# A change to a kernel

A Trainium2 kernel in raw Bass. Each change is traced through the code before it is run; then its result is given, and at the end why.

## The inputs

The reference program's inputs, by name, type and shape:

~~~text
x: float32 [16, 512, 256]
adj: float32 [512, 512]
L0_gnn_Wq: float32 [256, 256]
L0_gnn_Wk: float32 [256, 256]
L0_gnn_Wv: float32 [256, 256]
L1_gnn_weight: float32 [256, 256]
L1_gnn_bias: float32 [256]
L2_gnn_w3_w: float32 [256, 512]
L2_gnn_w3_b: float32 [256]
L2_gnn_u3_w: float32 [256, 256]
L2_gnn_u3_b: float32 [256]
L2_gnn_w4_w: float32 [256, 512]
L2_gnn_w4_b: float32 [256]
L2_gnn_w5_w: float32 [256, 512]
L2_gnn_w5_b: float32 [256]
L2_gnn_u5_w: float32 [256, 256]
L2_gnn_u5_b: float32 [256]
L3_gnn_Wq: float32 [256, 256]
L3_gnn_bq: float32 [256]
L3_gnn_Wk: float32 [256, 256]
L3_gnn_bk: float32 [256]
L3_gnn_Wv: float32 [256, 256]
L3_gnn_bv: float32 [256]
L3_gnn_Wo: float32 [256, 256]
L3_gnn_bo: float32 [256]
~~~

## The kernel

This version passes the check below. Parts that the changes do not touch are left out, as marked.

~~~python
import numpy as np
from contextlib import ExitStack
import concourse.bass as bass
from concourse import mybir
F32 = mybir.dt.float32
F32R = mybir.dt.float32r
ALU = mybir.AluOpType
ACT = mybir.ActivationFunctionType
AX = mybir.AxisListType
P = 128
STEPS = 3
HEADS = 8
EPS = 1e-5
NEG = 1.0e9
def gnn_stack(nc, x, x_t, adj, wq0, wk0, wv0, w1, b1, w3, bw3, u3, bu3, w4, bw4, w5, bw5, u5, bu5,
              wq, bq, wk, bk, wv, bv, wo, bo, out):
    B, N, D = x.shape
    NT = N // P
    DT = D // P
    HD = D // HEADS
    UNIT = 2 * DT * N
    CHUNKS = 16
    TILES = 2 * CHUNKS
    RING = 10
    SLOTS = 6
# ... lines 26 to 29 left out
    with ExitStack() as ctx:
        def sb(name, shape, dt=F32):
            return ctx.enter_context(nc.sbuf_tensor(name, shape, dt))
        def sem(name):
            return ctx.enter_context(nc.semaphore(name))
# ... lines 35 to 38 left out
        W = {n: sb(f"W_{n}", [P, 2, DT, D], F32R) for n in wnames}
# ... lines 40 to 65 left out
        def fview(word, a, b):
            return fa[:, word:word + a * b].rearrange("p (a b) -> p a b", a=a)
        def rview(unit, a, b, units=1):
            return ra[:, unit * UNIT:(unit + units) * UNIT].rearrange("p (s a b) -> p s a b", a=a, b=b)
        def whole(unit):
            return ra[:, unit * UNIT:(unit + 1) * UNIT].rearrange("p (a b) -> p a b", a=NT)
        def f32(v):
            return v.bitcast(F32)
        H, L = 0, 1
        XNS = rview(0, NT, D)
        HTS = rview(1, DT, N)
        AB0 = rview(2, DT, N)
        AB1 = rview(3, DT, N)
        UB, RELH, RELL = HTS, whole(3), whole(2)
        SRC = rview(4, 4, N, units=2)
        OT = rview(4, DT, N)
        STK = rview(6, 2, N, units=2)
        X3T = rview(7, DT, N)
        SC = fview(0, RING, N)
        X4 = fview(0, NT, D)
        LATER = RING * N
        REL = fview(LATER, NT, N)
        hT = fview(LATER, DT, N)
        tr = thv = fview(LATER + DT * N, DT, N)
        XS = fview(LATER + DT * N, NT, D)
        tz = fview(LATER + 2 * DT * N, DT, N)
        XIN = fview(LATER + 2 * DT * N, NT, D)
        XT = fview(LATER + 3 * DT * N, DT, N)
        xg, x3 = xn[:, 0], xn[:, 1]
        ps = ctx.enter_context(nc.psum_tensor("ps", [P, 8, N], F32))
        PT_BANK, O_BANK = 6, 7
        QK_BANK = (6, 7, 4, 5)
        CHAIN_G, CHAIN_T, CHAIN_O = 2 * 6 + 2 + 8 * STEPS, 4, 4
        def pair(b):
            return ps[:, b:b + 2, :]
        def natural(b):
            return ps[:, b:b + 2, :].rearrange("p b (t d) -> p (b t) d", d=D)
        def half(c):
            return slice(2 * c, 2 * c + 2)
        adj_in = sem("adj_loaded"); w0_in = sem("layer_0_weights_loaded"); w2_in = sem("layer_2_weights_loaded")
        w3_in = sem("other_weights_loaded"); c_set = sem("setup_dve_chain")
        VIA_PSUM = ["g0", "wv0", "w4", "wd", "w5", "u3", "u5"]
        WT_BANK = [4, 5, 6, 7, 0, 1, 2]
        DIRECT = ["w1", "wk", "wv", "wo", "wq"]
        s_act = sem("setup_act"); s_dve = sem("setup_dve"); s_pe = sem("setup_pe"); s_pool = sem("setup_pool")
        NW, ND = len(VIA_PSUM), len(DIRECT)
# ... lines 112 to 149 left out
        def settle(eng, who):
            eng.sem_inc(gates[who], 1)
# ... lines 152 to 159 left out
        def passes(eng, body):
            body(0, None, None)
            body(1, 0, None)
            with eng.Fori(0, B - 2) as it:
                body(it + 2, it + 1, it)
            body(None, B - 1, B - 2)
            body(None, None, B - 1)
        @block.sync
        def _(sp):
            def rows(ap):
                return ap.rearrange("(t p) d -> p t d", p=P)
# ... lines 171 to 227 left out
            def xT_lo(b):
                gp.wait_ge(xT_h, b + 1)
                nc.gpsimd.tensor_tensor(HTS[:, L], XT, f32(HTS[:, H]), ALU.subtract).then_inc(xT_l, 1)
# ... lines 231 to 240 left out
            def split_x(i):
                gp.wait_ge(x_in, 16 * i + 16)
                if not (isinstance(i, int) and i == 0):
                    gp.wait_ge(a_ps, i * 6)
                settle(gp, "pool")
                nc.gpsimd.tensor_scalar(XNS[:, H], XIN, 1.0, 1.0, ALU.mult, ALU.mult).then_inc(xs_h, 1)
                gp.wait_ge(xs_h, i + 1)
                nc.gpsimd.tensor_tensor(XNS[:, L], XIN, f32(XNS[:, H]), ALU.subtract).then_inc(xs_l, 1)
            def rstd_of(k, b):
                for c in range(2):
                    gp.wait_ge(ln_v[k], b * 2 + (c + 1))
                    nc.gpsimd.tensor_tensor(rstd[:, k, half(c)], veps[:, k, half(c)], mhalf[:, 0:2],
                                            ALU.pow).then_inc(ln_r[k], 1)
            def probabilities(b, k):
                gp.wait_ge(ex, b * TILES + (2 * k + 2))
                nc.gpsimd.tensor_tensor(rsum[:, 2 * k:2 * k + 2], esum[:, 2 * k:2 * k + 2], mhalf[:, 4:6],
                                        ALU.pow).then_inc(rs_r, 1)
                gp.wait_ge(rs_r, b * CHUNKS + (k + 1))
                settle(gp, "pool")
                for u in range(2):
                    g = (2 * k + u) % RING
                    nc.gpsimd.tensor_scalar(SC[:, g], SC[:, g], rsum[:, 2 * k + u:2 * k + u + 1], 1.0,
                                            ALU.mult, ALU.mult).then_inc(nrm, 1)
            def squares(i):
                gp.wait_ge(sq_f, i + 1)
                for s in range(1, NT):
                    nc.gpsimd.tensor_tensor(REL[:, 0], REL[:, 0], REL[:, s], ALU.add).then_inc(sq_s, 1)
                    if s < NT - 1:
                        gp.wait_ge(sq_s, i * (NT - 1) + s)
            def add_row(x, row, signal):
                for s in range(NT):
                    ins = nc.gpsimd.tensor_tensor(x[:, s], x[:, s], row[:, :], ALU.add)
                ins.then_inc(signal, 1)
# ... lines 274 to 307 left out
        def _(act):
            copy = nc.scalar.copy
            def xT_hi(b):
                act.wait_ge(xt_in, 16 * b + 16)
                copy(HTS[:, H], XT).then_inc(xT_h, 1)
# ... lines 313 to 317 left out
                    xT_hi(0)
                act.wait_ge(s_pe, wt_ps + k + 1)
                copy(W[name][:, H], ps[:, WT_BANK[k], :].rearrange("p (a b) -> p a b", a=DT)).then_inc(s_act, 1)
            act.wait_ge(s_dve, adjT_l + NT)
            nc.scalar.activation(REL, f32(adjT[:, L]), ACT.Abs, accum_out=inexact[:, 0:1]).then_inc(s_act, 1)
            act.wait_ge(w3_in, 16 * W3_LOADS)
            for name in DIRECT:
                if name == "wq":
                    act.wait_ge(s_pool, wq_s + 1)
                copy(W[name][:, H], direct[name]).then_inc(s_act, 1)
            def body(i, t, o):
                first = isinstance(i, int) and i == 0
                def prob_copy(b, k, c):
                    if k >= SLOTS:
                        act.wait_ge(pv, b * 4 + ((k - SLOTS) // 4 + 1))
                    elif o is not None and k < 4:
                        act.wait_ge(pv, o * 4 + 4)
                    act.wait_ge(pt_ps, b * TILES + (2 * k + c + 1))
                    copy(pT[:, k % SLOTS, half(c)], ps[:, PT_BANK, :].rearrange("p (a b) -> p a b", a=2)).then_inc(pt_c, 1)
                def exponentials(k):
                    for s in (2 * k, 2 * k + 1):
                        act.wait_ge(ttr, t * TILES + (s + 1))
                        nc.scalar.activation(SC[:, s % RING], SC[:, s % RING], ACT.Exp, bias=nmax[:, s:s + 1],
                                             scale=-1.0, accum_out=esum[:, s:s + 1]).then_inc(ex, 1)
                def out_hi(b, gr):
                    act.wait_ge(pv, b * 4 + (2 * gr + 2))
                    copy(OT[:, H, gr], ps[:, O_BANK, :]).then_inc(ot_h, 1)
                def tiles_hi(dst, b, ready, signal):
                    for d in range(DT):
                        act.wait_ge(ready, i * 2 + (d + 1))
                        copy(dst[:, H, d], ps[:, b + d]).then_inc(signal, 1)
                def y_hi(d):
                    act.wait_ge(y_ps, i * 2 + (d + 1))
                    copy(AB0[:, H, d], ps[:, 2 + d]).then_inc(y_h, 1)
                def rel_hi(c):
                    act.wait_ge(rel_f, i * 2 + (c + 1))
                    copy(RELH[:, half(c)], REL[:, half(c)]).then_inc(rel_h, 1)
                if i is not None:
                    y_hi(0)
                if o is not None:
                    prob_copy(o, 15, 0)
                if i is not None:
                    y_hi(1)
                if o is not None:
                    prob_copy(o, 15, 1)
                if i is not None:
                    rel_hi(0)
                if o is not None:
                    out_hi(o, 1)
                if i is not None:
                    rel_hi(1)
                    act.wait_ge(rel_l, i * 2 + 2)
                    nc.scalar.activation(REL[:, :, :], REL[:, :, :], ACT.Square).then_inc(sq_f, 1)
                    tiles_hi(UB, 0, u_ps, u_h)
                if t is not None:
                    for d in range(DT):
                        act.wait_ge(x3_ps, t * 2 + (d + 1))
                        copy(X3T[:, H, d], ps[:, 4 + d]).then_inc(x3_h, 1)
                    for k in range(4):
                        act.wait_ge(qk_ps, t * 4 + (k + 1))
                        if isinstance(t, int) and t == 0:
                            act.wait_ge(s_dve, biases + 1)
                        nc.scalar.activation(SRC[:, k // 2, 2 * (k % 2)], ps[:, QK_BANK[k]], ACT.Identity,
                                             bias=cols[:, (BQ, BK)[k % 2], k // 2:k // 2 + 1]).then_inc(qk_h, 1)
                if i is not None:
                    for c in range(2):
                        act.wait_ge(x1s_f, i * 2 + (c + 1))
                        copy(XNS[:, H, half(c)], XS[:, half(c)]).then_inc(x1s_h, 1)
                    tiles_hi(AB0, 0, t_ps, t_h)
                if t is not None:
                    exponentials(0)
                    act.wait_ge(vv_ps, t + 1)
                    copy(vf[:, :, :], natural(6)).then_inc(vv_r, 1)
                    exponentials(1)
                if i is not None:
                    for c in range(2):
                        act.wait_ge(x2_r, i * 2 + (c + 1))
                        copy(XNS[:, H, half(c)], xg[:, half(c)]).then_inc(xn_h, 1)
                if t is not None:
                    prob_copy(t, 0, 0)
                    exponentials(2)
                    prob_copy(t, 0, 1)
                    prob_copy(t, 1, 0)
                if i is not None:
                    for d in range(DT):
                        act.wait_ge(hT_ps, i * 2 + (d + 1))
                        copy(hT[:, d], ps[:, 2 + d]).then_inc(h_c, 1)
                    for d in range(DT):
                        act.wait_ge(h_c, i * 2 + (d + 1))
                        copy(HTS[:, H, d], hT[:, d]).then_inc(hT_h, 1)
                if t is not None:
                    prob_copy(t, 1, 1)
                    exponentials(3)
                    prob_copy(t, 2, 0)
                for j in range(STEPS):
                    A, B_, C, E = [4 * (j + 1) + k for k in range(4)]
                    if i is not None:
                        m = i * 6 + 2 * j
                        for d in range(DT):
                            act.wait_ge(a_ps, m + (d + 1))
                            copy(AB0[:, H, d], ps[:, d]).then_inc(a_h, 1)
                    if t is not None:
                        if j == 0:
                            prob_copy(t, 2, 1)
                        prob_copy(t, A - 1, 0)
                        exponentials(A)
                    if i is not None:
                        for d in range(DT):
                            act.wait_ge(r_ps, m + (d + 1))
                            nc.scalar.activation(tr[:, d], ps[:, 2 + d], ACT.Tanh, bias=cols[:, BR, d:d + 1],
                                                 scale=0.5).then_inc(r_t, 1)
                    if t is not None:
                        prob_copy(t, A - 1, 1)
                        exponentials(B_)
                        prob_copy(t, A, 0)
                    if i is not None:
                        for d in range(DT):
                            act.wait_ge(z_ps, m + (d + 1))
                            nc.scalar.activation(tz[:, d], ps[:, 2 + d], ACT.Tanh, bias=cols[:, BZ, d:d + 1],
                                                 scale=0.5).then_inc(z_t, 1)
                    if t is not None:
                        prob_copy(t, A, 1)
                        if j == 2:
                            out_hi(t, 0)
                        exponentials(C)
                        prob_copy(t, B_, 0)
                    if i is not None:
                        for d in range(DT):
                            act.wait_ge(v_ps, m + (d + 1))
                            nc.scalar.activation(thv[:, d], ps[:, d], ACT.Tanh,
                                                 bias=cols[:, BH, d:d + 1]).then_inc(v_t, 1)
                    if t is not None:
                        prob_copy(t, B_, 1)
                        exponentials(E)
                    if i is not None:
                        if j < STEPS - 1:
                            for d in range(DT):
                                act.wait_ge(h_f, m + (d + 1))
                                copy(HTS[:, H, d], hT[:, d]).then_inc(hT_h, 1)
                            for c in range(2):
                                act.wait_ge(tp_ps, m + (c + 1))
                                copy(XNS[:, H, half(c)], natural(0)[:, half(c)]).then_inc(xn_h, 1)
                        else:
                            xT_hi(i + 1)
                    if t is not None:
                        prob_copy(t, C, 0)
                        prob_copy(t, C, 1)
            passes(act, body)
        @block.vector
        def _(dve):
            TT, STT, TS = nc.vector.tensor_tensor, nc.vector.scalar_tensor_tensor, nc.vector.tensor_scalar
            steps = [0]
            def prep(ins):
                steps[0] += 1
                ins.then_inc(c_set, 1)
            def settled():
                dve.wait_ge(c_set, steps[0])
            dve.wait_ge(adj_in, 16)
            prep(nc.vector.reduce_sum(dtmp[:, 0, :], adj_n[:, :, :], AX.X))
            settled()
            TS(dtmp[:, 1, :], dtmp[:, 0, :], 1.2e-38, None, ALU.max).then_inc(s_dve, 1)
            for s in range(NT):
                dve.wait_ge(s_act, adjT_h + s + 1)
                TT(adjT[:, L, s], ps[:, s, :], f32(adjT[:, H, s]), ALU.subtract).then_inc(s_dve, 1)
            dve.wait_ge(w2_in, 16 * 5)
            prep(TT(st4[:, :, 0:D], st4[:, :, 0:D], st4[:, :, D:2 * D], ALU.add))
            prep(TT(st3[:, :, 0:D], st3[:, :, 0:D], st3[:, :, D:2 * D], ALU.add))
            settled()
            dve.sem_inc(s_dve, 1)
            TT(st3[:, :, 0:D], st3[:, :, 0:D], st4[:, :, 0:D], ALU.subtract).then_inc(s_dve, 1)
            TT(st5[:, :, 0:D], st5[:, :, 0:D], st5[:, :, D:2 * D], ALU.add).then_inc(s_dve, 1)
            TS(stu5, stu5, 0.5, None, ALU.mult).then_inc(s_dve, 1)
            dve.wait_ge(s_pool, deg_r + 1)
            prep(TS(dtmp[:, 0, :], dtmp[:, 0, :], 0.0, None, ALU.is_gt))
            settled()
            prep(TT(dinv[:, :], dtmp[:, 0, :], dtmp[:, 2, :], ALU.mult))
            for k, name in enumerate(VIA_PSUM):
                dve.wait_ge(s_act, wt_h + k + 1)
                TT(W[name][:, L], ps[:, WT_BANK[k], :].rearrange("p (a b) -> p a b", a=DT), f32(W[name][:, H]),
                   ALU.subtract).then_inc(s_dve, 1)
            dve.wait_ge(s_act, lo_sum + 1)
            TS(inexact[:, 1:2], inexact[:, 0:1], 0.0, None, ALU.not_equal).then_inc(s_dve, 1)
            dve.wait_ge(s_pe, flag_ps + 1)
            nc.vector.tensor_copy(any_lo[:, :], ps[0:1, 4, 0:1]).then_inc(s_dve, 1)
            dve.wait_ge(w3_in, 16 * W3_LOADS)
            dve.wait_ge(s_pool, consts + 5)
            for d in range(DT):
                ins = TS(bvb[:, d, :], ident[:, :], 0.0, cols[:, BV, d:d + 1], ALU.mult, ALU.add)
            ins.then_inc(s_dve, 1)
            prep(TS(cols[:, BQ, :], cols[:, BQ, :], float(HD) ** -0.5, None, ALU.mult))
            prep(TT(cols[:, BZ, :], cols[:, BW3, :], cols[:, BU3, :], ALU.add))
            prep(TT(cols[:, BR, :], cols[:, BW4, :], cols[:, BU3, :], ALU.add))
            prep(TT(cols[:, BH, :], cols[:, BW5, :], cols[:, BU5, :], ALU.add))
            settled()
            prep(TS(cols[:, BZ, :], cols[:, BZ, :], 0.5, None, ALU.mult))
            prep(TS(cols[:, BR, :], cols[:, BR, :], 0.5, None, ALU.mult))
            settled()
            dve.wait_ge(s_pe, crow_ps + 1)
            TT(crow[:, :], crow[:, :], ps[:, 5, 0:D], ALU.add).then_inc(s_dve, 1)
            def body(i, t, o):
                first = isinstance(i, int) and i == 0
                count = {"g": 0, "t": 0, "o": 0}
                chains = {"g": (c_g, i, CHAIN_G), "t": (c_t, t, CHAIN_T), "o": (c_o, o, CHAIN_O)}
                def mark(which, ins):
                    count[which] += 1
                    ins.then_inc(chains[which][0], 1)
                    return count[which]
                def after(which, n):
                    s, b, per = chains[which]
                    dve.wait_ge(s, b * per + n)
                def stats_of(which, x, k, c):
                    for s in (2 * c, 2 * c + 1):
                        ins = nc.vector.bn_stats(stats[:, k, s, :], x[:, s, :])
                    return mark(which, ins)
                def aggregate(which, k, c, n):
                    after(which, n)
                    settle(dve, "dve")
                    for s in (2 * c, 2 * c + 1):
                        ins = nc.vector.bn_aggr(mv[:, k, s, :], stats[:, k, s, :])
                    return mark(which, ins)
                def variance(which, k, c, n):
                    after(which, n)
                    TS(veps[:, k, half(c)], mv[:, k, half(c), 1], EPS, None, ALU.add).then_inc(ln_v[k], 1)
                def normalize(dst, x, k, c, b, signal=None):
                    dve.wait_ge(ln_r[k], b * 2 + (c + 1))
                    for s in (2 * c, 2 * c + 1):
                        ins = TS(dst[:, s], x[:, s], mv[:, k, s, 0:1], rstd[:, k, s:s + 1], ALU.subtract, ALU.mult)
                    if signal is not None:
                        ins.then_inc(signal, 1)
                def statistics(which, x, k, sums):
                    marks = []
                    for c in range(2):
                        after(which, sums[c])
                        marks.append(stats_of(which, x, k, c))
                    marks = [aggregate(which, k, c, marks[c]) for c in range(2)]
                    for c in range(2):
                        variance(which, k, c, marks[c])
                def tile_lo(dst, b, d, ready, value, signal):
                    dve.wait_ge(ready, value)
                    TT(dst[:, L, d], ps[:, b + d], f32(dst[:, H, d]), ALU.subtract).then_inc(signal, 1)
                def out_lo(b, gr):
                    dve.wait_ge(ot_h, b * 2 + (gr + 1))
                    TT(OT[:, L, gr], ps[:, O_BANK, :], f32(OT[:, H, gr]), ALU.subtract).then_inc(ot_l, 1)
                def masked(k):
                    if k == 0 and o is not None:
                        dve.wait_ge(out_done, 16 * o + 16)
                    if k == 0 and isinstance(t, int) and t == 0:
                        dve.wait_ge(s_pool, mask_r + 1)
                    for u in range(2):
                        s = 2 * k + u
                        dve.wait_ge(sc_ps, t * TILES + (s + 1))
                        settle(dve, "dve")
                        nc.vector.tensor_tensor_reduce(
                            out=SC[:, s % RING], in0=ps[:, 4 + u], in1=mask[:, 2 * (k % 8 // 4) + u], scale=-1.0,
                            scalar=3.0e38, op0=ALU.add, op1=ALU.min, accum_out=nmax[:, s:s + 1]).then_inc(ttr, 1)
                def rel_of(c):
                    dve.wait_ge(s_ps, i * 2 + (c + 1))
                    TT(REL[:, half(c)], pair(2 * c), adj_n[:, half(c)], ALU.mult).then_inc(rel_f, 1)
                def rel_lo(c):
                    dve.wait_ge(s_ps, i * 2 + 2)
                    dve.wait_ge(rel_h, i * 2 + (c + 1))
                    TT(RELL[:, half(c)], REL[:, half(c)], f32(RELH[:, half(c)]), ALU.subtract).then_inc(rel_l, 1)
# ... lines 580 to 596 left out
                    rel_of(0)
                if o is not None:
                    out_lo(o, 1)
                if i is not None:
                    rel_of(1)
                    rel_lo(0)
                    rel_lo(1)
                if o is not None:
                    dve.wait_ge(yo_ps, o * 2 + 2)
                    dve.wait_ge(xc_r, o + 1)
                    TT(X4, natural(4), x3, ALU.add).then_inc(x4a, 1)
                if t is not None:
                    if o is not None:
                        dve.wait_ge(x4a, o + 1)
                    normalize(x3, xg, 2, 0, t)
                    normalize(x3, xg, 2, 1, t, x3_r)
                if i is not None:
                    tile_lo(UB, 0, 0, u_h, i * 2 + 1, u_l)
                    tile_lo(UB, 0, 1, u_h, i * 2 + 2, u_l)
                if t is not None:
                    for d in range(DT):
                        tile_lo(X3T, 4, d, x3_h, t * 2 + (d + 1), x3_l)
                if o is not None:
                    dve.wait_ge(x4a, o + 1)
                    n0, n1 = stats_of("o", X4, 3, 0), stats_of("o", X4, 3, 1)
                    n0, n1 = aggregate("o", 3, 0, n0), aggregate("o", 3, 1, n1)
                    variance("o", 3, 0, n0)
                    variance("o", 3, 1, n1)
                if i is not None:
                    dve.wait_ge(ssq_ps, i + 1)
                    nc.vector.tensor_copy(ssq[:, :], ps[:, 0, 0:NT]).then_inc(ssq_c, 1)
                if o is not None:
                    normalize(X4, X4, 3, 0, o)
                    normalize(X4, X4, 3, 1, o, x4_r)
                if i is not None:
                    dve.wait_ge(rn_r, i + 1)
                    if first:
                        dve.wait_ge(s_pool, wd_l + ND)
                    sums = []
                    for c in range(2):
                        dve.wait_ge(o_ps, i * 2 + (c + 1))
                        for s in (2 * c, 2 * c + 1):
                            ins = STT(xg[:, s], natural(2)[:, s], rnorm[:, s:s + 1], XIN[:, s], ALU.mult, ALU.add)
                        sums.append(mark("g", ins))
                    statistics("g", xg, 0, sums)
                def qk_lo(k):
                    dve.wait_ge(qk_h, t * 4 + (k + 1))
                    STT(SRC[:, k // 2, 2 * (k % 2) + L], ps[:, QK_BANK[k]], cols[:, (BQ, BK)[k % 2], k // 2:k // 2 + 1],
                        f32(SRC[:, k // 2, 2 * (k % 2)]), ALU.add, ALU.subtract).then_inc(qk_l, 1)
                if t is not None:
                    qk_lo(0)
                    qk_lo(1)
                if i is not None:
                    for c in range(2):
                        dve.wait_ge(ln_r[0], i * 2 + (c + 1))
                        n = mark("g", TT(rsd[:, half(c)], rstd[:, 0, half(c)], dinv[:, half(c)], ALU.mult))
                        after("g", n)
                        for s in (2 * c, 2 * c + 1):
                            ins = TS(XS[:, s], xg[:, s], mv[:, 0, s, 0:1], rsd[:, s:s + 1], ALU.subtract, ALU.mult)
                        ins.then_inc(x1s_f, 1)
                    for c in range(2):
                        dve.wait_ge(x1s_h, i * 2 + (c + 1))
                        TT(XNS[:, L, half(c)], XS[:, half(c)], f32(XNS[:, H, half(c)]), ALU.subtract).then_inc(x1s_l, 1)
                    normalize(xg, xg, 0, 0, i)
                    normalize(xg, xg, 0, 1, i, x1_r)
                if t is not None:
                    qk_lo(2)
                    qk_lo(3)
                if i is not None:
                    for d in range(DT):
                        tile_lo(AB0, 0, d, t_h, i * 2 + (d + 1), t_l)
                if t is not None:
                    masked(0)
                if i is not None:
                    dve.wait_ge(xb_r, i + 1)
                    sums = []
                    for c in range(2):
                        dve.wait_ge(o1_ps, i * 2 + (c + 1))
                        for s in (2 * c, 2 * c + 1):
                            ins = STT(xg[:, s], natural(2)[:, s], dinv[:, s:s + 1], xg[:, s], ALU.mult, ALU.add)
                        sums.append(mark("g", ins))
                    statistics("g", xg, 1, sums)
                if t is not None:
                    masked(1)
                if i is not None:
                    normalize(xg, xg, 1, 0, i, x2_r)
                    normalize(xg, xg, 1, 1, i, x2_r)
                    for c in range(2):
                        dve.wait_ge(xn_h, i * 6 + (c + 1))
                        TT(XNS[:, L, half(c)], xg[:, half(c)], f32(XNS[:, H, half(c)]), ALU.subtract).then_inc(xn_l, 1)
                if t is not None:
                    masked(2)
                    masked(3)
                if i is not None:
                    for d in range(DT):
                        dve.wait_ge(hT_h, i * 6 + (d + 1))
                        TT(HTS[:, L, d], hT[:, d], f32(HTS[:, H, d]), ALU.subtract).then_inc(hT_l, 1)
                for j in range(STEPS):
                    A, B_, C, E = [4 * (j + 1) + k for k in range(4)]
                    if i is not None:
                        m = i * 6 + 2 * j
                        for d in range(DT):
                            tile_lo(AB0, 0, d, a_h, m + (d + 1), a_l)
                    if t is not None:
                        masked(A)
                    if i is not None:
                        for d in range(DT):
                            dve.wait_ge(r_t, m + (d + 1))
                            after("g", mark("g", STT(tr[:, d], tr[:, d], 1.0, hT[:, d], ALU.add, ALU.mult)))
                            after("g", mark("g", nc.vector.tensor_copy(AB1[:, H, d], tr[:, d])))
                            TT(AB1[:, L, d], tr[:, d], f32(AB1[:, H, d]), ALU.subtract).then_inc(rh_l, 1)
                    if t is not None:
                        masked(B_)
                        if j == 2:
                            out_lo(t, 0)
                        masked(C)
                        masked(E)
                    if i is not None:
                        for d in range(DT):
                            dve.wait_ge(v_t, m + (d + 1))
                            after("g", mark("g", TT(thv[:, d], thv[:, d], hT[:, d], ALU.subtract)))
                            dve.wait_ge(z_t, m + (d + 1))
                            after("g", mark("g", STT(tz[:, d], tz[:, d], 1.0, thv[:, d], ALU.add, ALU.mult)))
                            STT(hT[:, d], tz[:, d], 0.5, hT[:, d], ALU.mult, ALU.add).then_inc(h_f, 1)
                        if j < STEPS - 1:
                            for d in range(DT):
                                dve.wait_ge(hT_h, m + (2 + d + 1))
                                TT(HTS[:, L, d], hT[:, d], f32(HTS[:, H, d]), ALU.subtract).then_inc(hT_l, 1)
                            for c in range(2):
                                dve.wait_ge(xn_h, m + (2 + c + 1))
                                TT(XNS[:, L, half(c)], natural(0)[:, half(c)], f32(XNS[:, H, half(c)]),
                                   ALU.subtract).then_inc(xn_l, 1)
                for which, (s, b, per) in chains.items():
                    assert b is None or count[which] == per, (which, count[which])
            passes(dve, body)
        @block.tensor
        def _(pe):
            mm = nc.tensor.matmul
            def mm3(dst, w_h, w_l, m_h, m_l, first, last, again=False):
                mm(dst, w_h, m_h, start=first, stop=False, skip_group_check=again)
                mm(dst, w_l, m_h, start=False, stop=False, skip_group_check=again)
                return mm(dst, w_h, m_l, start=False, stop=last, skip_group_check=again)
            def block_of(b, w, src, q, d, first, last, again=False):
                c = slice(q * P, (q + 1) * P)
                return mm3(ps[:, b + q, :], w[:, H, d, c], w[:, L, d, c], src[:, H, d], src[:, L, d],
                           first, last, again)
            def natural_tiles(b, src, w, c, signal):
                for s in (2 * c, 2 * c + 1):
                    cols_s = slice(s * P, (s + 1) * P)
                    for d in range(DT):
                        ins = mm3(natural(b)[:, s], src[:, H, d, cols_s], src[:, L, d, cols_s], w[:, H, d], w[:, L, d],
                                  d == 0, d == DT - 1)
                if signal is not None:
                    ins.then_inc(signal, 1)
                return ins
            def gather(xs, ready, value, signal):
                for c in range(2):
                    pe.wait_ge(ready, value + c)
                    for q in range(DT):
                        if c == 0 and q == 1:
                            pe.wait_ge(ready, value + 1)
                        for s in (2 * c, 2 * c + 1):
                            part = slice(q * P, (q + 1) * P)
                            mm(ps[:, q, :], xs[:, H, s, part], adjT[:, H, s], start=s == 0, stop=False)
                            if s < NT - 1:
                                mm(ps[:, q, :], xs[:, L, s, part], adjT[:, H, s], start=False, stop=False)
                with pe.If(lo_words > 0):
                    for q in range(DT):
                        for s in range(NT):
                            mm(ps[:, q, :], xs[:, H, s, q * P:(q + 1) * P], adjT[:, L, s], start=False, stop=False)
                for q in range(DT):
                    mm(ps[:, q, :], xs[:, L, NT - 1, q * P:(q + 1) * P], adjT[:, H, NT - 1],
                       start=False, stop=True).then_inc(signal, 1)
            pe.wait_ge(s_pool, consts + 5)
            pe.wait_ge(adj_in, 16)
            for s in range(NT):
                for r in range(NT):
                    ins = nc.tensor.transpose(ps[:, s, r * P:(r + 1) * P], adj_n[:, r, s * P:(s + 1) * P],
                                              ident[:, :])
                ins.then_inc(s_pe, 1)
            pe.wait_ge(w0_in, 16 * 3)
            for d in range(DT):
                for e in range(DT):
                    ins = mm(ps[:, WT_BANK[0], d * D:(d + 1) * D], stq0[:, e, d * P:(d + 1) * P], stk0[:, e, :],
                             start=e == 0, stop=e == DT - 1)
            ins.then_inc(s_pe, 1)
            for k, src in enumerate((stv0, st4, st3, st5, stu3, stu5), 1):
                if k >= 2:
                    pe.wait_ge(s_dve, w2_sum + min(k - 1, 4))
                if k >= 4:
                    pe.wait_ge(s_dve, adjT_l + k - 3)
                for d in range(DT):
                    for q in range(DT):
                        ins = nc.tensor.transpose(ps[:, WT_BANK[k], d * D + q * P:d * D + (q + 1) * P],
                                                  src[:, q, d * P:(d + 1) * P], ident[:, :])
                ins.then_inc(s_pe, 1)
            pe.wait_ge(s_dve, wt_l + NW)
            pe.wait_ge(s_dve, lo_flag + 1)
            mm(ps[0:1, 4, 0:1], inexact[:, 1:2], ones1[:, :], start=True, stop=True).then_inc(s_pe, 1)
            pe.wait_ge(s_dve, bv_r + 1)
            for d in range(DT):
                ins = mm(ps[:, 5, 0:D], bvb[:, d, :], sto[:, d, :], start=d == 0, stop=d == DT - 1)
            ins.then_inc(s_pe, 1)
            pe.wait_ge(s_dve, flag + 1)
            lo_words = pe.value_load(any_lo[0:1, 0:1])
            def body(i, t, o):
                first = isinstance(i, int) and i == 0
                def score(k):
                    slot = k % 4
                    if k % 4 == slot and k % 8 < 4:
                        pe.wait_ge(stk[slot], t * 128 + 64 * (k // 8 + 1))
                    for u in range(2):
                        if k == 0:
                            pe.wait_ge(qk_l, t * 4 + (3 + u))
                        else:
                            pe.wait_ge(ttr, t * TILES + (2 * k - 1 + u))
                        q = 2 * (k % 8 // 4) + u
                        mm(ps[:, 4 + u, :], STK[:, slot, 0, q * P:(q + 1) * P], STK[:, slot, 1, :],
                           start=True, stop=True).then_inc(sc_ps, 1)
                def back(b, k, c):
                    if c == 0:
                        pe.wait_ge(nrm, b * TILES + (2 * k + 2))
                    if k == 0 and c == 0:
                        pe.wait_ge(vv_r, b + 1)
                    else:
                        pe.wait_ge(pt_c, b * TILES + (2 * k + c))
                    dst = ps[:, PT_BANK, :].rearrange("p (a b) -> p a b", a=2)
                    for a in range(2):
                        for u in range(2):
                            kt = 2 * c + a
                            ins = nc.tensor.transpose(dst[:, a, u * P:(u + 1) * P],
                                                      SC[:, (2 * k + u) % RING, kt * P:(kt + 1) * P], ident[:, :])
                    ins.then_inc(pt_ps, 1)
                def values(b, m):
                    gr, hf = m // 2, m % 2
                    pe.wait_ge(pt_c, b * TILES + 8 * (m + 1))
                    if m == 2:
                        pe.wait_ge(ot_l, b * 2 + 1)
                    for kt in range(NT):
                        for e in range(4):
                            head = gr * 4 + e
                            ins = mm(ps[e * HD:(e + 1) * HD, O_BANK, hf * 2 * P:(hf + 1) * 2 * P],
                                     vf[:, kt, head * HD:(head + 1) * HD], pT[:, (4 * m + e) % SLOTS, kt],
                                     start=kt == 0, stop=kt == NT - 1)
                    ins.then_inc(pv, 1)
                def y_of(q):
                    for d in range(DT):
                        ins = block_of(2, W["g0"], HTS, q, d, d == 0, d == DT - 1)
                    ins.then_inc(y_ps, 1)
                def gram(s):
                    c = slice(s * P, (s + 1) * P)
                    for d in range(DT):
                        if s == 0:
                            pe.wait_ge(y_l, i * 2 + (d + 1))
                        ins = mm3(ps[:, s, :], HTS[:, H, d, c], HTS[:, L, d, c], AB0[:, H, d], AB0[:, L, d],
                                  d == 0, d == DT - 1)
                    return ins
# ... lines 854 to 857 left out
                    y_of(0)
                if o is not None:
                    back(o, 15, 0)
                if i is not None:
                    y_of(1)
                if o is not None:
                    back(o, 15, 1)
                if i is not None:
                    if not first:
                        pe.wait_ge(x3a, i * 2)
                    gram(0)
                    gram(1).then_inc(s_ps, 1)
                if o is not None:
                    values(o, 3)
                if i is not None:
                    gram(2)
                    gram(3).then_inc(s_ps, 1)
                if o is not None:
                    pe.wait_ge(ot_l, o * 2 + 2)
                    natural_tiles(4, OT, W["wo"], 0, yo_ps)
                    natural_tiles(4, OT, W["wo"], 1, yo_ps)
                if i is not None:
                    pe.wait_ge(xs_l, i + 1)
                    for s in range(NT):
                        if s % 2 == 0:
                            pe.wait_ge(rel_l, i * 2 + (s // 2 + 1))
                        for q in range(DT):
                            c = slice(q * P, (q + 1) * P)
                            ins = mm3(ps[:, q, :], XNS[:, H, s, c], XNS[:, L, s, c], RELH[:, s], RELL[:, s],
                                      s == 0, s == NT - 1)
                            if s == NT - 1:
                                ins.then_inc(u_ps, 1)
                if t is not None:
                    if o is not None:
                        pe.wait_ge(x4a, o + 1)
                    pe.wait_ge(x3_r, t + 1)
                    for d in range(DT):
                        for s in range(NT):
                            ins = nc.tensor.transpose(ps[:, 4 + d, s * P:(s + 1) * P], x3[:, s, d * P:(d + 1) * P],
                                                      ident[:, :])
                        ins.then_inc(x3_ps, 1)
                if i is not None:
                    pe.wait_ge(u_l, i * 2 + 2)
                    natural_tiles(2, UB, W["wv0"], 0, o_ps)
                    pe.wait_ge(sq_s, i * (NT - 1) + (NT - 1))
                    for s in range(NT):
                        ins = mm(ps[:, 0, s:s + 1], REL[:, 0, s * P:(s + 1) * P], ones1[:, :], start=True, stop=True)
                    ins.then_inc(ssq_ps, 1)
                    natural_tiles(2, UB, W["wv0"], 1, o_ps)
                if t is not None:
                    pe.wait_ge(x3_l, t * 2 + 2)
                    if isinstance(t, int) and t == 0:
                        pe.wait_ge(s_pool, wd_l + ND)
                    for k in range(4):
                        w, c = W[("wq", "wk")[k % 2]], slice(k // 2 * P, (k // 2 + 1) * P)
                        for d in range(DT):
                            ins = mm3(ps[:, QK_BANK[k], :], w[:, H, d, c], w[:, L, d, c], X3T[:, H, d], X3T[:, L, d],
                                      d == 0, d == DT - 1)
                        ins.then_inc(qk_ps, 1)
                if i is not None:
                    pe.wait_ge(ssq_c, i + 1)
                    gather(XNS, x1s_l, i * 2 + 1, t_ps)
                if t is not None:
                    score(0)
                if i is not None:
                    if first:
                        pe.wait_ge(s_pool, wd_l + ND)
                    pe.wait_ge(t_l, i * 2 + 2)
                    natural_tiles(2, AB0, W["w1"], 0, o1_ps)
                    natural_tiles(2, AB0, W["w1"], 1, o1_ps)
                if t is not None:
                    score(1)
                    pe.wait_ge(qk_l, t * 4 + 2)
                    natural_tiles(6, X3T, W["wv"], 0, None)
                    natural_tiles(6, X3T, W["wv"], 1, vv_ps)
                    score(2)
                    back(t, 0, 0)
                    score(3)
                    back(t, 0, 1)
                    back(t, 1, 0)
                    back(t, 1, 1)
                if i is not None:
                    for s in range(NT):
                        if s % 2 == 0:
                            pe.wait_ge(x2_r, i * 2 + (s // 2 + 1))
                        for d in range(DT):
                            ins = nc.tensor.transpose(ps[:, 2 + d, s * P:(s + 1) * P], xg[:, s, d * P:(d + 1) * P],
                                                      ident[:, :])
                            if s == NT - 1:
                                ins.then_inc(hT_ps, 1)
                if t is not None:
                    back(t, 2, 0)
                def u3_of(j):
                    if j > 0:
                        pe.wait_ge(z_t, i * 6 + 2 * j)
                    for d in range(DT):
                        pe.wait_ge(hT_l, i * 6 + (2 * j + d + 1))
                        for q in range(DT):
                            block_of(2, W["u3"], HTS, q, d, d == 0, False)
                for j in range(STEPS):
                    A, B_, C, E = [4 * (j + 1) + k for k in range(4)]
                    if i is not None:
                        m = i * 6 + 2 * j
                        if j > 0:
                            u3_of(j)
                    if i is not None:
                        gather(XNS, xn_l, m + 1, a_ps)
                    if t is not None:
                        if j == 0:
                            back(t, 2, 1)
                        back(t, A - 1, 0)
                        score(A)
                    if i is not None:
                        if j == 0:
                            u3_of(j)
                        for d in range(DT):
                            pe.wait_ge(a_l, m + (d + 1))
                            for q in range(DT):
                                ins = block_of(2, W["w4"], AB0, q, d, False, d == DT - 1)
                                if d == DT - 1:
                                    ins.then_inc(r_ps, 1)
                    if t is not None:
                        back(t, A - 1, 1)
                        score(B_)
                    if i is not None:
                        pe.wait_ge(a_l, m + 2)
                        for d in range(DT):
                            for q in range(DT):
                                block_of(0, W["w5"], AB0, q, d, d == 0, False)
                    if t is not None:
                        back(t, A, 0)
                        score(C)
                    if i is not None:
                        for q in range(DT):
                            pe.wait_ge(r_t, m + (q + 1))
                            for d in range(DT):
                                ins = block_of(2, W["wd"], AB0, q, d, False, d == DT - 1, True)
                            ins.then_inc(z_ps, 1)
                    if t is not None:
                        back(t, A, 1)
                        score(E)
                    for d in range(DT):
                        if i is not None:
                            pe.wait_ge(rh_l, m + (d + 1))
                            for q in range(DT):
                                ins = block_of(0, W["u5"], AB1, q, d, False, d == DT - 1)
                                if d == DT - 1:
                                    ins.then_inc(v_ps, 1)
                        if t is not None:
                            back(t, B_, d)
                    if t is not None:
                        values(t, j)
                    if i is not None:
                        pe.wait_ge(v_t, m + 2)
                    for d in range(DT):
                        if i is not None:
                            pe.wait_ge(h_f, m + (d + 1))
                            for s in range(NT):
                                ins = nc.tensor.transpose(natural(0)[:, s, d * P:(d + 1) * P],
                                                          hT[:, d, s * P:(s + 1) * P], ident[:, :])
                                if d == DT - 1 and s % 2 == 1:
                                    ins.then_inc(tp_ps, 1)
                        if t is not None:
                            back(t, C, d)
            passes(pe, body)
_INS = ["x", "x_T", "adj", "L0_gnn_Wq", "L0_gnn_Wk", "L0_gnn_Wv", "L1_gnn_weight", "L1_gnn_bias",
        "L2_gnn_w3_w", "L2_gnn_w3_b", "L2_gnn_u3_w", "L2_gnn_u3_b", "L2_gnn_w4_w", "L2_gnn_w4_b",
        "L2_gnn_w5_w", "L2_gnn_w5_b", "L2_gnn_u5_w", "L2_gnn_u5_b",
        "L3_gnn_Wq", "L3_gnn_bq", "L3_gnn_Wk", "L3_gnn_bk", "L3_gnn_Wv", "L3_gnn_bv", "L3_gnn_Wo", "L3_gnn_bo"]
def kernel(**inputs):
    import concourse.bacc as bacc
    from concourse.bass_utils import run_bass_kernel_spmd
    nc = bacc.Bacc("TRN2", target_bir_lowering=False, num_devices=1, dynamic_dma_scratch_size=2048)
    laid = {"x_T": np.asarray(inputs["x"]).transpose(0, 2, 1)}
    arrays, args = {}, []
    for name in _INS:
        a = np.ascontiguousarray(laid.get(name, inputs.get(name)))
        arrays[f"in_{name}"] = a
        args.append(nc.dram_tensor(f"in_{name}", a.shape, mybir.dt.from_np(a.dtype), kind="ExternalInput").ap())
    shape = tuple(inputs["x"].shape)
    args.append(nc.dram_tensor("out_0", shape, F32, kind="ExternalOutput").ap())
    gnn_stack(nc, *args)
    r = run_bass_kernel_spmd(nc, [arrays], core_ids=[0])
    return r.results[0]["out_0"]
~~~

## The check

Each version is built for the chip and then run in the instruction-level simulator with its race detector on. The run must end, and the outputs must be finite and agree with the reference within bounds. A version can fail by a data race, a semaphore race, a deadlock, NaN or inf, wrong values, a read of memory that it has not written, or a refusal by the build. The simulator fills memory that was never written with NaN and refuses most reads of bytes that still belong to an earlier tile.

## Change 1, to the kernel above

~~~diff
--- before.py
+++ after.py
@@ -960,13 +960,15 @@
                         m = i * 6 + 2 * j
                         if j > 0:
                             u3_of(j)
+                    if t is not None:
+                        score(A)
                     if i is not None:
                         gather(XNS, xn_l, m + 1, a_ps)
                     if t is not None:
                         if j == 0:
                             back(t, 2, 1)
                         back(t, A - 1, 0)
-                        score(A)
+                        score(B_)
                     if i is not None:
                         if j == 0:
                             u3_of(j)
@@ -978,7 +980,7 @@
                                     ins.then_inc(r_ps, 1)
                     if t is not None:
                         back(t, A - 1, 1)
-                        score(B_)
+                        score(C)
                     if i is not None:
                         pe.wait_ge(a_l, m + 2)
                         for d in range(DT):
@@ -986,7 +988,7 @@
                                 block_of(0, W["w5"], AB0, q, d, d == 0, False)
                     if t is not None:
                         back(t, A, 0)
-                        score(C)
+                        score(E)
                     if i is not None:
                         for q in range(DT):
                             pe.wait_ge(r_t, m + (q + 1))
@@ -995,7 +997,6 @@
                             ins.then_inc(z_ps, 1)
                     if t is not None:
                         back(t, A, 1)
-                        score(E)
                     for d in range(DT):
                         if i is not None:
                             pe.wait_ge(rh_l, m + (d + 1))
~~~

### Trace

1. The diff, hunk by hunk, all on the PE queue inside `for j in range(STEPS)`.
 - Hunk 1: `score(A)` moves above `gather(XNS, xn_l, m + 1, a_ps)`, and `score(B_)` takes its old place after `back(t, A - 1, 0)`. Touches PSUM banks 4 and 5, `sc_ps`, `ttr`, `stk`.
 - Hunk 2: after `back(t, A - 1, 1)`, `score(C)` replaces `score(B_)`.
 - Hunk 3: after `back(t, A, 0)`, `score(E)` replaces `score(C)`.
 - Hunk 4: `score(E)` after `back(t, A, 1)` is gone. Each pair is still scored once, in order.

2. Banks 4 and 5: can an earlier score overwrite an unread one? `pe.wait_ge(ttr, t * TILES + (2 * k - 1 + u))` at k=4 waits for 7 then 8, which are the tiles 6 and 7 of `masked(3)`, one bank each. The wait travels with the call, so each bank is drained before reuse.

3. SC ring: `masked(k)` writes slots `s % RING` and, for k > 0, waits only for `sc_ps`, so the reuse is ordered by PE position. It needs `back(k-5, 1)` ahead of `score(k)`. At j=0: `score(4)` takes slots 8, 9, last held by pair 14 of the previous graph, transposed in the previous pass. `score(5)`, `score(6)`, `score(7)` need backs 0, 1 and 2; `back(t, 2, 1)` sits just ahead of `score(5)`. At j=1, `score(8)` needs `back(3, 1)`, and `score(11)` needs `back(6, 1)`; both were issued in j=0. The skill's PSUM page says matmuls start and complete in program order on this engine, and the increment is attached to the matmul. The ring stays ordered.

4. STK: `score(8)` has the wait `stk[0]` >= 128 for t=0. The loads on the sync queue are left out; the printed wait goes with the call.

5. Hunk 1, waits: `score(B_)` needs `masked(A)`. DVE runs `tile_lo(AB0, ..., a_h)` first; ACT gives `a_h` after `a_ps`, whose gather is ahead of `score(B_)` on PE. `sc_ps` for A is already issued. No cycle here.

6. Hunk 2: `score(C)` needs `masked(B_)`, which on DVE follows the `r_t` block. ACT produces `r_t` after `r_ps` and `exponentials(A)`; the w4 blocks that signal `r_ps` precede `back(t, A - 1, 1)` and `score(C)`. `prob_copy(t, A - 1, 0)` has its back earlier as well. This is satisfied for every j.

7. Hunk 3 at j=0 and j=1: `score(E)` needs the first tile of `masked(C)`. For j=0, E=7 and the wait is `ttr` >= 13. DVE runs `masked(B_)` and then `masked(C)` directly, since `out_lo` is only for j == 2. `sc_ps` for C was issued. ACT does not have to pass its z block first, so j=0 and j=1 go through.

8. Hunk 3 at j=2, body(1, 0, None), so t=0, A=12, B_=13, C=14, E=15. `score(15)` with u=0 waits for `ttr` >= 2*15-1 = 29. `masked(13)` leaves `ttr` at 28, so `masked(14)` must run its first tile. Between them on DVE stands:
 `if j == 2: out_lo(t, 0)`
 which does `dve.wait_ge(ot_h, b * 2 + (gr + 1))`, here `ot_h` >= 1.

9. Who raises `ot_h`? Only `out_hi`. For t=0 the first is ACT's `out_hi(t, 0)` at j=2. Ahead of it on ACT are `act.wait_ge(z_ps, m + (d + 1))` and `prob_copy(t, A, 1)`, which waits for `pt_ps` >= 2*12+1+1 = 26, from `back(t, 12, 1)`. In this body `o` is None, so `out_hi(o, 1)` gives nothing.

10. Where are those on PE? The `wd` blocks with `ins.then_inc(z_ps, 1)` and `back(t, A, 1)` both come after the new `score(E)`. PE at `score(15)` waits for `ttr` 29; DVE in `out_lo` waits for `ot_h`; ACT waits first for `z_ps`, then for `pt_ps` 26; PE must pass `score(15)` to give either. The circle is closed. Its `pv` wait, >= 2, is already met by `values` at j=0 and j=1, so it plays no part.

11. Was the former order free of this? There `score(C)` stood at this place and needed only `masked(13)`, ahead of `out_lo`; `score(E)` came after `z_ps` and `back(t, A, 1)`. The moved call lost exactly that predecessor.

12. Weighing: steps 2 to 7 show no earlier fault in the printed lines, and the circle of steps 8 to 10 has no timing in it. It will be met in the first pass that has a t, at j=2. The forecast is a deadlock among PE, DVE and ACT.

Verdict before the run: it deadlocks (chance of passing: 2 in 100).

### Result

The version deadlocked.

~~~text
DeadlockException: Deadlock detected!
simulate(): machine quiescent with 44 timeline(s) still parked — deadlock:
  core 0 I-1215: parked on SemWait { wait: SyncWait { sync_type: semaphore, id: 161, ant_name: Some("z_ps"), wait_mode: sem_ge_imm, wait_value: Some(11), wait_reg: None }, receive_overhead_ns: 8 }
  core 0 I-135: parked on SemWait { wait: SyncWait { sync_type: semaphore, id: 166, ant_name: Some("h_ready"), wait_mode: sem_ge_imm, wait_value: Some(12), wait_reg: None }, receive_overhead_ns: 0 }
  core 0 I-2434: parked on SemWait { wait: SyncWait { sync_type: semaphore, id: 191, ant_name: Some("ot_h"), wait_mode: sem_ge_imm, wait_value: Some(1), wait_reg: None }, receive_overhead_ns: 7 }
  core 0 I-4583: parked on SemWait { wait: SyncWait { sync_type: semaphore, id: 184, ant_name: Some("score_masked"), wait_mode: sem_ge_imm, wait_value: Some(29), wait_reg: None }, receive_overhead_ns: 29 }
[cut]
~~~

## Trying a fix

Steps 8 to 10 found this fault: PE waits for `score_masked` 29 in `score(15)`, DVE for `ot_h` 1 in `out_lo`, ACT for `z_ps` 11. One repair is to let `masked(14)` run before DVE waits for `ot_h`; swapping them keeps every moved score.

~~~diff
--- before.py
+++ after.py
@@ -708,7 +708,7 @@
                     if t is not None:
                         masked(B_)
+                        masked(C)
                         if j == 2:
                             out_lo(t, 0)
-                        masked(C)
                         masked(E)
                     if i is not None:
~~~

`masked(14)` needs only its scores, so it raises `ttr` to 30 and `score(15)` passes. PE then gives `z_ps` and `back(t, 12, 1)`, ACT reaches `out_hi`, and `out_lo` follows ahead of `masked(15)`. The SC slots of pair 14 were last read by `back(9, 1)`, earlier on PE. `values(t, 2)` still finds its `ot_l`. The left-out gates and STK loads carry the remaining risk, which looks small. Chance of passing: 88 in 100.

The patched version passed the check.

The pass confirms that `masked(14)` ahead of `out_lo(t, 0)` breaks the circle, with all scores kept at their moved places; no second fault showed. The patched version was not run on a chip. This cures the fault. It gives up the start of `out_lo(t, 0)` before `masked(14)`, so `ot_l` for `values(t, 2)` now comes behind that pair too.

## Why change 1 failed

The deciding rule comes from the code: each engine's waits run in program order, so a wait moved earlier on PE must not need work that DVE or ACT can reach only after a later PE call. Before the change, `score(E)` stood behind the `wd` blocks and `back(t, A, 1)`, which protected it.

A chip would hang too (not run), since the Trainium skill's page on debugging hangs lists an unsatisfiable set of semaphore waits as a cause.

The trace in hindsight. The forecast was right, and by the real cause; steps 8 to 10 decided it. The wait of 11 on `z_ps` also fits i = 1, j = 2, as step 8 set out with `body(1, 0, None)`.

Recounted and sound: waits 7 and 8 in step 2, 13 in step 7, `pt_ps` 26 in step 9, `pv` 2 in step 10, and 128 in step 4.

Step 4 rested partly on the left-out sync loads. The patched version's pass supports steps 2 to 7 in the simulator, since it keeps the early scores. It settles nothing about a chip.

To carry over. When a producer call is issued earlier on one engine, follow its wait through every call that stands ahead of its signaller on the other engines, in every iteration, including one that carries an extra call such as `out_lo` at j == 2. Check that none of them needs work now issued after the moved call.
